# Final layernorm phase rebuilt in batches of four tiles with direct matmuls from the sums, and a PSUM copy of the iota row for the one-hot builds

A Trainium2 kernel in raw Bass, reviewed for correctness before it was run.

## The reference

~~~python
import numpy as np
import jax
import jax.numpy as jnp
def _softmax(x, axis=-1):
    return jax.nn.softmax(x, axis=axis)
def _gelu(x):
    return jax.nn.gelu(x, approximate=True)
def _silu(x):
    return jax.nn.silu(x)
def _sigmoid(x):
    return jax.nn.sigmoid(x)
def _layernorm(x, axis=-1, eps=1e-05):
    m = jnp.mean(x, axis=axis, keepdims=True)
    v = jnp.var(x, axis=axis, keepdims=True)
    return (x - m) / jnp.sqrt(v + eps)
def _scatter_add(tgt, idx, src, axis=0):
    return tgt.at[idx].add(src)
def _segment_sum(src, seg, n):
    return jax.ops.segment_sum(src, seg, n)
kernel_name = 'mk_gnn_resnorm_d2_gnn_r8_118ed0'
def setup_inputs(seed: int=0):
    np.random.seed(seed)
    _w = jnp.asarray
    def _rec_inputs():
        import jax
        import jax.numpy as jnp
        _gk = jax.random.key(seed)
        x = -0.0002117 + 1 * jax.random.normal(jax.random.fold_in(_gk, 1), (6250, 256), jnp.float32)
        _s = jax.random.randint(jax.random.fold_in(_gk, 2), (50000,), 0, 6250, jnp.int32)
        _d = jax.random.randint(jax.random.fold_in(_gk, 3), (50000,), 0, 6250, jnp.int32)
        _loop = jnp.arange(6250, dtype=jnp.int32)
        src = jnp.concatenate([_s, _d, _loop])
        dst = jnp.concatenate([_d, _s, _loop])
        _o = jnp.argsort(dst, stable=True)
        src = src[_o]
        dst = dst[_o]
        edge_weight = jax.random.uniform(jax.random.fold_in(_gk, 13), (106250,), jnp.float32, 0.0, 0.999998)
        edge_weight_n2 = jax.random.uniform(jax.random.fold_in(_gk, 14), (106250,), jnp.float32, 0.0, 0.999998)
        return (x, src, dst, edge_weight, edge_weight_n2)
    x, src, dst, edge_weight, edge_weight_n2 = _rec_inputs()
    def _L0_gnn_setup():
        import jax, jax.numpy as jnp
        import numpy as np
        N_NODES = 12500
        N_EDGES = 100000
        DIM = 256
        EPS = 1e-05
        key = jax.random.key(seed)
        ks = jax.random.split(key, 12)
        H = DIM
        s = 1.0 / np.sqrt(H)
        s2 = 1.0 / np.sqrt(2 * H)
        return {'feat': jax.random.normal(ks[0], (N_NODES, DIM), dtype=jnp.float32), 'src': jax.random.randint(ks[1], (N_EDGES,), 0, N_NODES, dtype=jnp.int32), 'dst': jax.random.randint(ks[2], (N_EDGES,), 0, N_NODES, dtype=jnp.int32), 'iw': jax.random.uniform(ks[3], (N_EDGES,), dtype=jnp.float32), 'ow': jax.random.uniform(ks[4], (N_EDGES,), dtype=jnp.float32), 'gamma': jnp.ones((DIM,), jnp.float32), 'beta': jnp.zeros((DIM,), jnp.float32), 'W_in': jax.random.uniform(ks[5], (H, H), jnp.float32, -s, s), 'b_in': jax.random.uniform(ks[6], (H,), jnp.float32, -s, s), 'W_out': jax.random.uniform(ks[7], (H, H), jnp.float32, -s, s), 'b_out': jax.random.uniform(ks[8], (H,), jnp.float32, -s, s), 'W_x2i': jax.random.uniform(ks[9], (2 * H, 2 * H), jnp.float32, -s2, s2), 'b_x2i': jax.random.uniform(ks[10], (2 * H,), jnp.float32, -s2, s2), 'W_h2h': jax.random.uniform(ks[11], (H, 2 * H), jnp.float32, -s, s)}
    _L0_gnn_all = _L0_gnn_setup()
    _L0_gnn_in = {k: v for k, v in _L0_gnn_all.items() if k in ('gamma', 'beta', 'W_in', 'b_in', 'W_out', 'b_out', 'W_x2i', 'b_x2i', 'W_h2h')}
    del _L0_gnn_all
    def _L1_gnn_setup():
        import jax, jax.numpy as jnp
        import numpy as np
        N = 12500
        E = 400000
        F_IN = 256
        F_OUT = 256
        def _spmm(edge_index, edge_weight, x, n):
            dst, src = (edge_index[0], edge_index[1])
            msg = edge_weight[:, None] * x[src]
            return jax.ops.segment_sum(msg, dst, num_segments=n)
        key = jax.random.key(seed)
        k1, k2, k3, k4, k5 = jax.random.split(key, 5)
        feature = jax.random.normal(k1, (N, F_IN), dtype=jnp.float32)
        edge_index = jax.random.randint(k2, (2, E), 0, N)
        edge_weight = jax.random.uniform(k3, (E,), dtype=jnp.float32)
        stdv = 1.0 / np.sqrt(F_OUT)
        weight = jax.random.uniform(k4, (F_IN, F_OUT), dtype=jnp.float32, minval=-stdv, maxval=stdv)
        bias = jax.random.uniform(k5, (F_OUT,), dtype=jnp.float32, minval=-stdv, maxval=stdv)
        return {'feature': feature, 'edge_weight': edge_weight, 'weight': weight, 'bias': bias, 'edge_index': edge_index, 'mode': 2}
    _L1_gnn_all = _L1_gnn_setup()
    _L1_gnn_in = {k: v for k, v in _L1_gnn_all.items() if k in ('weight', 'bias')}
    del _L1_gnn_all
    return {'x': x, 'src': src, 'dst': dst, 'edge_weight': edge_weight, 'edge_weight_n2': edge_weight_n2, 'L0_gnn_gamma': _L0_gnn_in['gamma'], 'L0_gnn_beta': _L0_gnn_in['beta'], 'L0_gnn_W_in': _L0_gnn_in['W_in'], 'L0_gnn_b_in': _L0_gnn_in['b_in'], 'L0_gnn_W_out': _L0_gnn_in['W_out'], 'L0_gnn_b_out': _L0_gnn_in['b_out'], 'L0_gnn_W_x2i': _L0_gnn_in['W_x2i'], 'L0_gnn_b_x2i': _L0_gnn_in['b_x2i'], 'L0_gnn_W_h2h': _L0_gnn_in['W_h2h'], 'L1_gnn_weight': _L1_gnn_in['weight'], 'L1_gnn_bias': _L1_gnn_in['bias']}
def reference(x, src, dst, edge_weight, edge_weight_n2, L0_gnn_gamma, L0_gnn_beta, L0_gnn_W_in, L0_gnn_b_in, L0_gnn_W_out, L0_gnn_b_out, L0_gnn_W_x2i, L0_gnn_b_x2i, L0_gnn_W_h2h, L1_gnn_weight, L1_gnn_bias):
    import jax
    import jax.numpy as jnp
    def _L0_gnn_ref(feat, src, dst, iw, ow, gamma, beta, W_in, b_in, W_out, b_out, W_x2i, b_x2i, W_h2h):
        import jax, jax.numpy as jnp
        import numpy as np
        N_NODES = 12500
        N_EDGES = 100000
        DIM = 256
        EPS = 1e-05
        N = feat.shape[0]
        num_steps = 1
        mean = jnp.mean(feat, axis=0)
        var = jnp.var(feat, axis=0)
        h = (feat - mean) * jax.lax.rsqrt(var + EPS) * gamma + beta
        for _ in range(num_steps):
            feat_in = h @ W_in + b_in
            feat_out = h @ W_out + b_out
            a_in = jax.ops.segment_sum(feat_in[src] * iw[:, None], dst, num_segments=N)
            a_out = jax.ops.segment_sum(feat_out[dst] * ow[:, None], src, num_segments=N)
            a = jnp.concatenate((a_in, a_out), axis=1)
            xi = a @ W_x2i + b_x2i
            hh = h @ W_h2h
            i_i, i_n = jnp.split(xi, 2, axis=1)
            h_i, h_n = jnp.split(hh, 2, axis=1)
            input_gate = jax.nn.sigmoid(i_i + h_i)
            new_gate = jnp.tanh(i_n + h_n)
            h = new_gate + input_gate * (h - new_gate)
        return h
    def _L1_gnn_ref(feature, edge_weight, weight, bias, edge_index, mode):
        import jax, jax.numpy as jnp
        import numpy as np
        N = 12500
        E = 400000
        F_IN = 256
        F_OUT = 256
        def _spmm(edge_index, edge_weight, x, n):
            dst, src = (edge_index[0], edge_index[1])
            msg = edge_weight[:, None] * x[src]
            return jax.ops.segment_sum(msg, dst, num_segments=n)
        if mode in (1, 2):
            feature = feature - jnp.mean(feature, axis=0, keepdims=True)
        if mode == 2:
            std = jnp.std(feature, axis=0, ddof=1) + 0.0001
            feature = feature / std
        support = _spmm(edge_index, edge_weight, feature, feature.shape[0])
        output = support @ weight
        return output + bias
    edge_index = jnp.stack([src, dst])
    x = _layernorm(x + _L0_gnn_ref(x, src, dst, edge_weight, edge_weight_n2, L0_gnn_gamma, L0_gnn_beta, L0_gnn_W_in, L0_gnn_b_in, L0_gnn_W_out, L0_gnn_b_out, L0_gnn_W_x2i, L0_gnn_b_x2i, L0_gnn_W_h2h), axis=-1)
    x = _layernorm(x + _L1_gnn_ref(x, edge_weight, L1_gnn_weight, L1_gnn_bias, edge_index, 2), axis=-1)
    return x
_drawn_inputs = setup_inputs
def setup_inputs(seed=0):
    import zlib
    import numpy as np
    out = dict(_drawn_inputs(seed))
    spreads = {'L0_gnn_gamma': (1.0, 0.2), 'L0_gnn_beta': (0.0, 0.1)}
    factors = {'L0_gnn_b_x2i': 8.0}
    for name, (base, spread) in spreads.items():
        noise = np.random.default_rng([zlib.crc32(name.encode()), seed]).standard_normal(out[name].shape)
        drawn = base * np.exp(spread * noise) if base else spread * noise
        out[name] = jnp.asarray(drawn.astype(out[name].dtype))
    for name, factor in factors.items():
        out[name] = (out[name] * factor).astype(out[name].dtype)
    return out
~~~

## The kernel before

This version passed the check below.

Parts that the change does not touch are left out, as marked.

~~~python
import concourse.bass as bass
import concourse.mybir as mybir
from contextlib import ExitStack
P = 128
N, D, E = 6250, 256, 106250
NT = -(-N // P)
NTP = NT + 1
FULL = N // P
TAIL = N - FULL * P
CPG = 4
GE = CPG * P
NG = -(-(E // GE + NT) // 8) * 8
NG_PLAIN = -(-(-(-E // GE)) // 8) * 8
NC = NG * CPG
UR = 256
NU = E // UR + NT
RW = 4
SUMS = 258
MW = 260
MROWS = NU * UR + NG * GE - E
SPAN = 6
SPANS = FULL // SPAN
FIRST = 23
GATES = 3
RING = 4
LAST_ROWS = 11
LAST_HOTS = 6
LAST_SUMS = 3
NCH = -(-(E // P + NT) // (4 * CPG)) * 4 * CPG
DEST_BITS = 10
EPS = 1e-5
F32 = mybir.dt.float32
I32 = mybir.dt.int32
ALU = mybir.AluOpType
ACT = mybir.ActivationFunctionType
AX = mybir.AxisListType
# ... lines 37 to 57 left out
def gnn_program(nc, x, src, dst, edge_weight, edge_weight_n2, gamma, beta, w_in, b_in, w_out, b_out,
                w_x2i, b_x2i, w_h2h, w_l1, b_l1, out):
    ctx = ExitStack()
    with ctx:
        def sb(name, shape, dt=F32):
            return ctx.enter_context(nc.sbuf_tensor(name, shape, dt))
        def dram(name, shape, dt=F32):
            return nc.dram_tensor(name, shape, dt, kind="Internal").ap()
        class Semaphores(dict):
            def __missing__(self, name):
                self[name] = ctx.enter_context(nc.semaphore(name))
                return self[name]
        S = Semaphores()
# ... lines 71 to 79 left out
        X_AT = RING * CPG * MW + 2 * NC
        work = sb("work", [P, X_AT + 4160])
        def area(at, shape, dt=F32):
            n = 1
            for d in shape:
# ... lines 85 to 150 left out
        hot = area(hot_at, [2, CPG, P])
        hot_b = [area(hot_at + 1024 + k * GE, [CPG, P]) for k in range(2)] + [v.rearrange("p (a b) -> p a b", b=P) for v in (bio_b, bx_b)]
        hot_w = area(hot_at + 1024, [2, CPG, P])
        tab = area(hot_at + 2048, [2, D])
        place_b = area(hot_at + 2560, [2, GE])
        extra = hot_at + 3584
        cx, cg, ct = (area(extra + a, [n]) for a, n in ((0, D), (D, 3 * D), (4 * D, D)))
        pair = area(hot_at + 2048, [RING, 4, MW])
        gates_in = columns[:, 8 * D:8 * D + GATES * 4 * D].rearrange("p (k n) -> p k n", k=GATES)
        ub, gb = area(2048, [2, 2 * D]), area(3072, [2, 2 * D])
        st = area(hot_at, [2, 4, P])
        node_rows = area(hot_at + 2048, [2, D])
        result = area(3072, [4, D])
        xn, hn = area(hot_at + 1024, [2, D]), area(hot_at + 1536, [2, D])
        shifted = area(hot_at + 1024, [2, 2 * D])
        mean_t = area(hot_at + 2048, [2, P])
        last_hot = [hot[:, k, :, :] for k in range(2)] + [area(hot_at + 2304 + k * GE, [CPG, P]) for k in range(LAST_HOTS - 2)]
        last_rows = [big[:, k, :, 0:D] for k in range(RING)] + [area(hot_at + 2304 + (LAST_HOTS - 2) * GE, [CPG, D])] + [
            columns[:, 4 * NU + k * CPG * D:4 * NU + (k + 1) * CPG * D].rearrange("p (j d) -> p j d", d=D)
            for k in range(LAST_ROWS - RING - 1)]
        xs, xt = area(X_AT, [RING, 2 * D]), area(X_AT + 3904, [D])
        shift_t, bio_t, w_t = area(X_AT + 2048, [2, P]), area(X_AT + 2304, [4, P]), area(X_AT + 2880, [8, P])
        const_row = xs[0:1, 2:4, :]
        in_sums = node_a[:, :, :].rearrange("p t d -> p (t d)").rearrange("p (k n) -> p k n", k=2)
        low_tiles = NTP // 2
        in_w_row = flat_c[0:1, low_tiles * MW:low_tiles * MW + NTP * P]
        in_w = sb("in_w", [P, NT])
        const_b = area(0, [2, 2 * D])
        def hot_flat(h):
            return hot[:, h, :, :].rearrange("p a b -> p (a b)")
        def halves(v):
            return v.rearrange("p (k n) -> p k n", k=2)
        def bank(name, n=1):
            return ctx.enter_context(nc.psum_tensor(name, [P, n * 2 * D], F32))
        ps, two_banks = [bank(f"ps{i}") for i in range(6)], bank("ps67", 2)
        ps += [two_banks[:, k * 2 * D:(k + 1) * 2 * D] for k in range(2)]
        picked = two_banks[:, 0:NC]
        def tile_of(table, t, d=D):
            return table[:, bass.ds(t, 1), 0:d].rearrange("p o d -> p (o d)")
        def row_view(v):
# ... lines 191 to 193 left out
        PLAIN, ALL = NG_PLAIN // RING, NG // RING
        PAIRS = NU // 2
        PAIRS_T = PAIRS // (PLAIN - FIRST)
        PACKED = NTP // 2
        LOW_BITS, WIN_BITS = 13, 6
        RANKED = 1 + (PACKED + 1) // 2
        BASES_T = 6
        LAST = NCH // CPG
        LAST_TURNS = LAST // RING
        LOADS_W = 11 * 16
        STATS = FULL // 2 + 1
        SUMMED = FULL // (2 * RING)
        SQUARED = SUMMED + 1 + FULL // 4
        SHIFTS = SQUARED + 5
        XPAIRS = FULL // 2
        X_SHIFT = 1 + XPAIRS // RING
        PREP = RANKED + 1
        block = ctx.enter_context(nc.Block())
        @block.sync
        def _(sp):
            sp.wait_ge(S["pads_set"], 1)
            full2 = (E - P * GE) // GE
            even = full2 // 16 * 16
            for a, to, loaded in edges:
                v = to.rearrange("p (h q) -> p h q", h=2)
                rows = a[0:(P + full2) * GE].rearrange("(g q) -> g q", q=GE)
                sp.dma_start(v[:, 0, :], rows[0:P, :]).then_inc(S[loaded], 16)
                sp.dma_start(v[0:even, 1, :], rows[P:P + even, :]).then_inc(S[loaded], 16)
            sp.wait_ge(S["flagged"], 1)
            general = nc.sync.value_load(flag[0:1, 0:1], min_val=0, max_val=1)
# ... lines 224 to 253 left out
            for w in range(NTP):
                r = nc.sync.value_load(fill_row[0:1, w:w + 1], min_val=0, max_val=NU * UR)
                sp.dma_start(messages[bass.ds(r, UR), :].rearrange("(p j) c -> p j c", p=P),
                             zeros[:, :, :].broadcast_to([P, UR // P, MW])).then_inc(S["zero_rows"], 16)
            sp.wait_ge(S["const_made"], 1)
            sp.dma_start(const_rows.rearrange("(o k) n -> o (k n)", o=1), const_row.rearrange("p k n -> p (k n)")).then_inc(S["const_moved"], 16)
# ... lines 260 to 262 left out
            def out_loads(g, s):
# ... lines 264 to 266 left out
                sp.dma_start(place_b[:, s % 2, :],
                             row_view(place_row[bass.ds(g * GE, GE)]).broadcast_to([P, GE])).then_inc(S[f"out_load{s % 2}"], 16)
            def out_turn(i):
                for s in range(RING):
# ... lines 271 to 316 left out
            sp.dma_start(const_b.rearrange("p k n -> p (k n)"),
                         const_rows.rearrange("(o k) n -> o (k n)", o=1).broadcast_to([P, 4 * D])).then_inc(S["const_moved"], 16)
            def x1_store(k, n=SPAN):
                sp.wait_ge(S["x1_made"], k * SPAN + n)
                sp.dma_start(x1_table[bass.ds(k * (SPAN * P), n * P), :].rearrange("(t p) d -> p t d", p=P),
                             node_c[:, bass.ds(k * SPAN, n), 0:D]).then_inc(S["x1_stored"], 16)
            for t in range(3 * SPAN):
                gates_load(t, t % GATES)
            with sp.Fori(3, SPANS) as i:
                for s in range(SPAN):
                    gates_load(SPAN * i + s, s % GATES)
                    if s == SPAN - 1:
                        x1_store(i - 3)
            gates_load(FULL, 0)
            for k in range(SPANS - 3, SPANS - 1):
                x1_store(k)
            x1_store(SPANS - 1, SPAN + 1)
            sp.wait_ge(S["x1_stored"], 16 * SPANS)
            sp.sem_inc(S["x1_ready"], 1)
            def result_store(t, s):
                sp.wait_ge(S["result"], t + 1)
                if isinstance(t, int) and t == FULL:
                    for lo, hi in ((0, TAIL // 16 * 16), (TAIL // 16 * 16, TAIL)):
                        sp.dma_start(out[FULL * P + lo:FULL * P + hi, :], result[lo:hi, s, :]).then_inc(S[f"result_stored{s}"], 16)
                else:
                    sp.dma_start(out[bass.ds(t * P, P), :], result[:, s, :]).then_inc(S[f"result_stored{s}"], 16)
            over_tiles(sp, result_store, turn=4)
            sp.wait_ge(S["result_stored0"], 16 * (FULL // 4 + 2))
            for s in range(1, 4):
                sp.wait_ge(S[f"result_stored{s}"], 16 * (FULL // 4))
            sp.wait_ge(S["zero_rows"], 16 * NTP)
        @block.gpsimd
        def _(pool):
            link = Chain(pool, S["constants"])
            nc.gpsimd.memset(ones[:, :], 1.0)
            link(nc.gpsimd.memset(ident[:, :], 0.0))
            link(nc.gpsimd.affine_select(out=ident[:, :], in_=ident[:, :], compare_op=ALU.not_equal, fill=1.0,
                                         base=0, pattern=[[-1, P]], channel_multiplier=1))
            link(nc.gpsimd.affine_select(out=upper[:, :], in_=ones[:, :], compare_op=ALU.is_gt, fill=0.0,
                                         base=0, pattern=[[1, P]], channel_multiplier=-1))
            nc.gpsimd.memset(zeros[:, :, :], 0.0)
            nc.gpsimd.memset(eps_c[:, :], EPS)
# ... lines 359 to 361 left out
            nc.gpsimd.iota(iota_w[:, :], [[1, NTP]], base=0, channel_multiplier=0,
                           allow_small_or_imprecise_dtypes=True).then_inc(S["constants"], 2)
            nc.gpsimd.memset(node_a[:, :, :], 0.0).then_inc(S["constants"], 1)
            pool.wait_ge(S["flagged"], 1)
            general = nc.gpsimd.value_load(flag[0:1, 0:1], min_val=0, max_val=1)
            with pool.If(general):
                pool.wait_ge(S["re_cleared"], 16 * (NG // 16))
                with pool.Fori(0, NC // RING) as i:
                    pool.wait_ge(S["re_staged"], i + 1)
                    pool.sem_inc(S["may"], 1)
                    for j in range(RING):
                        nc.gpsimd.indirect_dma_start(
                            out=records, out_offset=bass.IndirectOffsetOnAxis(ap=stage[:, j, 0:1], axis=0),
                            in_=rec_put[:, j, :], in_offset=None, bounds_check=NG * GE - 1, oob_is_err=False).then_inc(S["re_put"], 16)
            def gather(table, tag, lo, hi):
                with pool.Fori(lo, hi) as i:
                    for s in range(RING):
# ... lines 379 to 386 left out
            gather(x, "in", 0, FIRST)
            def scatter(lo, hi):
                with pool.Fori(lo, hi) as i:
                    for s in range(RING):
# ... lines 391 to 406 left out
            def x_and_new(t, s):
# ... lines 408 to 410 left out
                new = gb[:, s % 2, D:2 * D]
                nc.gpsimd.tensor_tensor(hn[:, s % 2, :], gates_in[:, s % GATES, 2 * D:3 * D], new, ALU.subtract).then_inc(S["hn_made"], 1)
                nc.gpsimd.tensor_tensor(xn[:, s % 2, :], new, gates_in[:, s % GATES, 3 * D:4 * D], ALU.add).then_inc(S["xn_made"], 1)
                y = tile_of(node_c, t)
# ... lines 415 to 418 left out
                pool.sem_inc(S["may"], 1)
                nc.gpsimd.tensor_tensor(y, y, xn[:, s % 2, :], ALU.add).then_inc(S["e_y"], 1)
            over_tiles(pool, x_and_new, turn=SPAN)
            pool.wait_ge(S["x1_ready"], 1)
# ... lines 423 to 435 left out
        def _(act):
# ... lines 437 to 498 left out
            act.wait_ge(S["prep_mm"], 2)
            nc.scalar.activation(bio_t, ps[1][:, :].rearrange("p (k n) -> p k n", k=4), ACT.Copy).then_inc(S["prep_out"], 1)
            scale_turn(PREP + 3)
            act.wait_ge(S["prep_mm"], 3)
# ... lines 503 to 508 left out
            def out_turn(i, tiles):
                for s in range(RING):
# ... lines 511 to 519 left out
                    if s == 0 and tiles:
                        act.wait_ge(S["c_turned"], i + 1)
                        need(act, S["c_mm"], i)
                        nc.scalar.activation(ct, ps[6][:, 0:D], ACT.Copy).then_inc(S["c_out"], 1)
            act.wait_ge(S["slots_ready"], 1)
            out_turn(0, True)
# ... lines 526 to 532 left out
            def keep(q, k, n):
# ... lines 534 to 538 left out
                for u in range(2):
                    need(act, S["back_kept"], 2 * q + u)
                    nc.scalar.activation(back_id[:, bass.ds(to[u], 2)], pair[:, k, 2 * u:2 * u + 2, D + 3], ACT.Copy)
                    nc.scalar.activation(back[:, bass.ds(to[u], 2), :], pair[:, k, 2 * u:2 * u + 2, D + 1:D + 3],
                                         ACT.Copy).then_inc(S["back_kept"], 1)
            act.wait_ge(S["back_load0"], 16)
            act.sem_inc(S["may"], 1)
            nc.scalar.activation(back_id[:, 2 * NU - NT:2 * NU], zeros[:, 0, 0:NT], ACT.Copy)
            nc.scalar.activation(back[:, 2 * NU - NT:2 * NU, :].rearrange("p c k -> p (c k)"), zeros[:, 0, 0:2 * NT],
                                 ACT.Copy).then_inc(S["back_cleared"], 1)
            act.wait_ge(S["back_cleared"], 1)
            with act.Fori(0, PLAIN - FIRST) as i:
# ... lines 551 to 560 left out
            def gates_step(t, s):
                r = 1 - s
                if is_tile(t):
                    need(act, S["e_turned"], t - 1)
                    act.sem_inc(S["may"], 1)
                    nc.scalar.activation(node_rows[:, s, :], tile_of(node_c, t), ACT.Copy).then_inc(S["e_rows"], 1)
                if is_tile(t - 1):
                    need(act, S["e_mm"], t - 2)
                    nc.scalar.activation(st[:, r, 0:2, :], in_sums[:, :, bass.ds((t - 1) * P, P)], ACT.Copy)
                    act.wait_ge(S["e_turned"], t)
                    nc.scalar.activation(st[:, r, 2:4, :], halves(ps[r][:, 0:D]), ACT.Copy).then_inc(S["e_out"], 1)
                if is_tile(t - 3):
                    act.wait_ge(S["gate_sums"], t - 2)
# ... lines 574 to 576 left out
                    nc.scalar.activation(gb[:, r, D:2 * D], ub[:, r, D:2 * D], ACT.Tanh).then_inc(S["gates_made"], 1)
                    nc.scalar.activation(in_sums[:, :, bass.ds((t - 3) * P, P)], halves(zeros[:, 0, 0:D]), ACT.Copy).then_inc(S["in_cleared"], 1)
            def deviation(k, n=SPAN):
                act.wait_ge(S["y_stats"], k + 1)
                act.sem_inc(S["may"], 1)
                nc.scalar.activation(rstd_all[:, bass.ds(k * SPAN, n)], mv_all[:, bass.ds(k * SPAN, n), 1], ACT.Sqrt,
                                     bias=eps_c[:, :]).then_inc(S["y_dev"], 1)
            for t in range(2 * SPAN):
                gates_step(t, t % 2)
# ... lines 586 to 593 left out
                    deviation(SPANS - 2)
            deviation(SPANS - 1, SPAN + 1)
            def square_pair(k, s, p=P, n=2):
                act.wait_ge(S["x1_shifted"], k + 1)
                act.sem_inc(S["may"], 1)
                nc.scalar.activation(shifted[0:p, s, 0:n * D], shifted[0:p, s, 0:n * D], ACT.Square).then_inc(S["x1_sq"], 1)
            for i in range(0, FULL // 4):
                for s in range(2):
                    square_pair(2 * i + s, s)
            square_pair(FULL // 2, 0, TAIL, 1)
            act.wait_ge(S["d_var"], 1)
            nc.scalar.activation(scale_b[:, :], scale_b[:, :], ACT.Sqrt).then_inc(S["d_var"], 1)
            act.wait_ge(S["second_done"], 1)
            def second_step(t, s):
                if is_tile(t):
                    act.wait_ge(S["e_mm"], NT + t - 1)
                    act.sem_inc(S["may"], 1)
                    nc.scalar.activation(st[:, s % 2, 0:2, :], halves(tile_of(node_a, t)), ACT.Copy).then_inc(S["e_out"], 1)
                if is_tile(t - 3):
                    r = (s - 3) % 4
                    act.wait_ge(S["e_mv"], NT + t - 2)
                    need(act, S["result"], t - 6)
                    act.sem_inc(S["may"], 1)
                    nc.scalar.activation(rstd[:, r, :], mv[:, r, 1:2], ACT.Sqrt, bias=eps_c[:, :]).then_inc(S["l_dev"], 1)
            over_tiles(act, second_step, 3, lag=7, turn=4)
        @block.tensor
        def _(pe):
            pe.wait_ge(S["constants"], 5)
            pe.wait_ge(S["widest"], 1)
            nc.tensor.matmul(ps[6][:, 0:1], ones[:, :], widest[:, :], start=True, stop=True).then_inc(S["widest"], 1)
            def place_sums(ready, done):
                pe.wait_ge(ready, 1)
                nc.tensor.matmul(ps[6][:, 0:NTP], upper[:, :], cnt[:, :], start=True, stop=True)
                nc.tensor.matmul(ps[7][:, 0:NTP], ones[:, :], cnt[:, :], start=True, stop=True).then_inc(done, 1)
            pe.wait_ge(S["flagged"], 1)
            general = nc.tensor.value_load(flag[0:1, 0:1], min_val=0, max_val=1)
            pe.wait_ge(S["weight_loaded"], 16 * 8)
# ... lines 631 to 640 left out
            pe.wait_ge(S["edges_final"], 1)
            def turn(to, v, half, turned):
                for j in range(CPG):
                    last = nc.tensor.transpose(to[:, j * P:(j + 1) * P], by_chunk(v)[:, half, j, :], ident[:, :])
# ... lines 645 to 669 left out
            def x_sum(i, s):
                pe.wait_ge(S[f"xs_loaded{s}"], 16 * i)
                nc.tensor.matmul(ps[0][:, :], ones[:, :], xs[:, s, :], start=isinstance(i, int) and s == 0, stop=False).then_inc(S["x_used"], 1)
            def x_square_sum(i, s):
                pe.wait_ge(S["x_sq"], RING * (i - X_SHIFT) + s - 1)
# ... lines 675 to 803 left out
            def gates_step(t, s):
# ... lines 805 to 810 left out
                if is_tile(t - 1):
                    r = 1 - s
                    pe.wait_ge(S["e_out"], t)
                    need(pe, S["gate_sums"], t - 2)
                    for k in range(4):
                        last = nc.tensor.matmul(ps[2 + r][:, :], st[:, r, k, :], wx[:, k, :], start=k == 0, stop=k == 3)
                    last.then_inc(S["e_mm"], 1)
            over_tiles(pe, gates_step, 1)
            def x1_sums(i, s):
# ... lines 820 to 822 left out
            def last_x1_sum():
                nc.tensor.matmul(ps[6][:, 0:D], ones[0:TAIL, :], node_c[0:TAIL, FULL, 0:D], start=False, stop=True).then_inc(S["x1_sum"], 1)
            def pair_sum(k, s, first=False):
                pe.wait_ge(S["x1_sq"], k + 1)
# ... lines 827 to 858 left out
            pe.wait_ge(S["d_var"], 3)
            for k in range(2):
                nc.tensor.transpose(ps[6][:, k * P:(k + 1) * P], mean_b[:, k * P:(k + 1) * P], ident[:, :])
                last = nc.tensor.transpose(ps[7][:, k * P:(k + 1) * P], scale_b[:, k * P:(k + 1) * P], ident[:, :])
            last.then_inc(S["d_turned"], 1)
            second_turn(SQUARED + 3)
            pe.wait_ge(S["w1_scaled"], 1)
            for k in range(2):
                last = nc.tensor.matmul(ps[7][:, 0:D], mean_t[:, k, :], w1[:, k, :], start=k == 0, stop=k == 1)
            last.then_inc(S["shift_mm"], 1)
            for i in range(SQUARED + 4, LAST_TURNS):
                second_turn(i)
            def second_step(t, s):
                if is_tile(t):
                    pe.wait_ge(S["e_out"], NT + t + 1)
                    pe.wait_ge(S["e_y"], NT + t - 1)
                    for k in range(2):
                        last = nc.tensor.matmul(ps[2 + s][:, 0:D], st[:, s, k, :], w1[:, k, :], start=k == 0, stop=k == 1)
                    last.then_inc(S["e_mm"], 1)
            over_tiles(pe, second_step)
        @block.vector
        def _(dve):
            link = Chain(dve, S["dve_chain"])
            V = nc.vector
            V.memset(raw_si[:, GE:2 * GE], NT * P)
            V.memset(raw_di[:, GE:2 * GE], N - 1)
            V.memset(raw[2][:, GE:2 * GE], 0.0)
            V.memset(raw[3][:, GE:2 * GE], 0.0)
            link(V.memset(xs[0:1, 0, 0:1], 0.0))
            dve.sem_inc(S["pads_set"], 1)
            dve.wait_ge(S["ends_loaded"], 16 * 8)
            V.tensor_copy(raw[0], raw_si)
# ... lines 891 to 1009 left out
            def x_shift(i, s):
                def run():
                    dve.wait_ge(S[f"xs_loaded{s}"], 16 * (i - X_SHIFT + XPAIRS // RING + 1))
                    mean = mean_b[:, :].rearrange("p (o d) -> p o d", o=1).broadcast_to([P, 2, D])
                    v = xs[:, s, :].rearrange("p (t d) -> p t d", t=2)
                    V.tensor_tensor(v, v, mean, ALU.subtract).then_inc(S["x_shifted"], 1)
                return run
            def x_shift_last():
                dve.wait_ge(S["x_sq_used"], XPAIRS - RING + 1)
                V.tensor_tensor(xs[0:TAIL, 0, 0:D], xt[0:TAIL, :], mean_b[0:TAIL, :], ALU.subtract).then_inc(S["x_shifted"], 1)
            def x_variance():
                dve.wait_ge(S["x_sq_used"], XPAIRS + 1)
# ... lines 1022 to 1038 left out
                V.tensor_tensor(bio_b, bio_b, ps[1][:, :], ALU.add)
                V.tensor_tensor(bx_b, bx_b, ps[2][:, :], ALU.add)
                for k in range(2):
                    last = V.tensor_scalar(wh[:, k, :], wh[:, k, :], dev[:, k:k + 1], None, ALU.mult)
                link(last)
                dve.sem_inc(S["biases"], 1)
            def scale_product(c):
                dve.wait_ge(S["prep_mm"], 3 + c)
                for k in range(2):
                    last = V.tensor_scalar(wx[:, 2 * c + k, :], ps[1 + 2 * k][:, :], dev[:, k:k + 1], None, ALU.mult)
                link(last)
                dve.sem_inc(S["w_scaled"], 1)
            def hot_in(g, s):
                need(dve, S["in_mm"], g - 1)
                V.tensor_tensor(hot[:, s % 2, :, :], iota[:, :].rearrange("p (o n) -> p o n", o=1).broadcast_to([P, CPG, P]),
                                place[:, bass.ds(g * CPG, CPG)].rearrange("p (c o) -> p c o", o=1).broadcast_to([P, CPG, P]),
                                ALU.is_equal).then_inc(S["in_hot"], 1)
            def two_lows(i, s):
                v = V.value_load(low_two[0:1, bass.ds(2 * i + s // 2, 1)], min_val=0, max_val=((N - P) << LOW_BITS) + N - P)
                return [(v & ((1 << LOW_BITS) - 1)).with_bounds(min_val=0, max_val=N - P),
                        (v >> LOW_BITS).with_bounds(min_val=0, max_val=N - P)]
            def add_in(g, s, low):
                dve.wait_ge(S["in_mm"], g + 1)
                need(dve, S["in_added"], g)
                o = in_sums[:, :, bass.ds(low, P)]
                V.tensor_tensor(o, o, halves(ps[4 + s % 2][:, 0:D]), ALU.add).then_inc(S["in_added"], 1)
            def in_turn(i, beside=(), first=False, last=False):
                for s in range(RING):
# ... lines 1067 to 1080 left out
                    for step in steps[1:]:
                        step()
            def in_start(lo):
                dve.sem_inc(S["may"], 1)
                for s in range(RING):
                    stage_in(lo * RING + s, s)
            def in_end(hi):
                add_in(hi * RING - 1, RING - 1, two_lows(hi - 1, 2)[1])
            def rank_steps(k):
# ... lines 1090 to 1200 left out
            in_end(FIRST)
            dve.wait_ge(S["in_added"], RING * FIRST)
            dve.wait_ge(S["base_chain"], 2 * NTP + 1)
            def turn_slots(lo, hi):
                a, m, h = slot[:, lo:hi], mask_i[:, lo:hi], scan_i[:, lo:hi]
                link(V.tensor_copy(a, rank[:, lo:hi]))
# ... lines 1207 to 1253 left out
            for i in range(n):
                V.memset(node_c[:, i * low_tiles // n:(i + 1) * low_tiles // n, :], 0.0).then_inc(S["sums_zeroed"], 1)
                out_turn(NT + i, False)
            with dve.If(general):
                with dve.Fori(PLAIN, ALL) as i:
                    out_turn(i, False)
                dve.wait_ge(S["w_added"], NG)
            dve.wait_ge(S["w_added"], NG_PLAIN)
            dve.sem_inc(S["w_summed"], 1)
            dve.wait_ge(S["w_turned"], 1)
            V.tensor_copy(in_w[:, :], ps[6][:, 0:NT])
            V.memset(node_c[:, low_tiles:NTP, :], 0.0).then_inc(S["sums_zeroed"], 1)
            for k in range(RING):
                dve.wait_ge(S[f"sent{k}"], 16 * CPG * PLAIN)
            with dve.If(general):
                for k in range(RING):
                    dve.wait_ge(S[f"sent{k}"], 16 * CPG * ALL)
            dve.wait_ge(S["sums_zeroed"], n + 1)
            def hot_back(q, k, n):
                dve.wait_ge(S[f"back_load{k}"], 16 * n)
                need(dve, S["back_mm"], 2 * (q - RING + 1))
                V.tensor_tensor(hot_b[k], iota[:, :].rearrange("p (o n) -> p o n", o=1).broadcast_to([P, CPG, P]),
                                pair[:, k, :, D + 2:D + 3].broadcast_to([P, CPG, P]), ALU.is_equal).then_inc(S["back_hot"], 1)
            def windows(n, of, table=four_wins):
                v = V.value_load(table[0:1, bass.ds(n, 1)], min_val=0, max_val=1 << (4 * WIN_BITS))
                return [((v >> (WIN_BITS * u)) & ((1 << WIN_BITS) - 1)).with_bounds(min_val=0, max_val=NT) for u in of]
            def add_back(q, k, u, w):
                dve.wait_ge(S["back_mm"], 2 * q + u + 1)
                need(dve, S["back_added"], 2 * q + u)
                o = tile_of(node_c, w, SUMS)
                V.tensor_tensor(o, o, ps[2 * (k % 2) + u][:, 0:SUMS], ALU.add).then_inc(S["back_added"], 1)
            def both_turn(i, first=False, last=False):
                for s in range(RING):
                    g, m = RING * (FIRST + i) + s, 2 * s
# ... lines 1288 to 1292 left out
                            add_back(q - 2, (m - 2) % RING, u, wins[u])
                    hot_back(q + 1, (m + 1) % RING, 2 * i + (m + 1) // RING + 1)
                    if lag:
                        for u in range(2):
                            add_back(q - 1, (m - 1) % RING, u, wins[2 + u])
                    if s % 2 == 0:
                        lows = two_lows(FIRST + i, s)
                    add_in(g, s, lows[s % 2])
                    if not last:
                        dve.sem_inc(S["may"], 1)
                        stage_in(g + RING, s)
                    if not (last and s == RING - 1):
                        hot_in(g + 1, (s + 1) % RING)
                    if not (last and m + 1 == PAIRS_T - 1):
                        hot_back(q + 2, (m + 2) % RING, 2 * i + (m + 2) // RING + 1)
            in_start(FIRST)
            hot_in(RING * FIRST, 0)
            hot_back(0, 0, 1)
            both_turn(0, first=True)
            with dve.Fori(1, PLAIN - FIRST - 1) as i:
                both_turn(i)
            both_turn(PLAIN - FIRST - 1, last=True)
            wins = windows(NU // 4 - 1, range(4))
            for n in range(4):
                add_back(PAIRS - 2 + n // 2, RING - 2 + n // 2, n % 2, wins[n])
            with dve.If(general):
                in_start(PLAIN)
                in_turn(PLAIN, first=True)
                with dve.Fori(PLAIN + 1, ALL - 1) as i:
# ... lines 1322 to 1328 left out
            dve.wait_ge(S["const_moved"], 32)
            def stats(y, t, s):
                dve.wait_ge(S["e_y"], t + 1)
                need(dve, S["e_mv"], t - 1)
                dve.sem_inc(S["may"], 1)
                V.bn_stats(bn6[:, s, :], y).then_inc(S["e_bn"], 1)
            def mean_var(t, s):
                dve.wait_ge(S["e_bn"], t + 1)
                need(dve, S["mv_kept"], t - 1)
                dve.sem_inc(S["may"], 1)
                V.bn_aggr(mv[:, s, :], bn6[:, s, :]).then_inc(S["e_mv"], 1)
            def gates_step(t, s):
                r = 1 - s
                if is_tile(t - 1):
                    chain = Chain(dve, S["u_chain"], 2 * (t - 1))
                    dve.wait_ge(S["e_mm"], t)
                    need(dve, S["gates_made"], t - 2)
                    dve.sem_inc(S["may"], 1)
# ... lines 1347 to 1354 left out
                if is_tile(t - 5):
                    dve.wait_ge(S["e_mv"], t - 4)
                    V.tensor_scalar(mv_all[:, bass.ds(t - 5, 1), :].rearrange("p a d -> p (a d)"), mv[:, r, :], 0.0, None,
                                    ALU.add).then_inc(S["mv_kept"], 1)
# ... lines 1359 to 1365 left out
            def normalise(t):
                V.tensor_scalar(tile_of(node_c, t), tile_of(node_c, t), mv_all[:, bass.ds(t, 1), 0], rstd_all[:, bass.ds(t, 1)],
                                ALU.subtract, ALU.mult).then_inc(S["x1_made"], 1)
            def inverse(k, n=SPAN):
                dve.wait_ge(S["y_dev"], k + 1)
                dve.sem_inc(S["may"], 1)
                r = rstd_all[:, bass.ds(k * SPAN, n)]
                V.reciprocal(r, r).then_inc(S["y_rstd"], 1)
            def kept(n):
                dve.wait_ge(S["mv_kept"], n)
# ... lines 1376 to 1421 left out
            def shift_pair(k, s):
                need(dve, S["x1_sq_used"], k - 1)
                mean = mean_b[:, :].rearrange("p (o d) -> p o d", o=1).broadcast_to([P, 2, D])
                V.tensor_tensor(shifted[:, s, :].rearrange("p (t d) -> p t d", t=2), node_c[:, bass.ds(2 * k, 2), 0:D], mean,
                                ALU.subtract).then_inc(S["x1_shifted"], 1)
            def shift_last(k, s):
                dve.wait_ge(S["x1_sq_used"], k - 1)
                V.tensor_tensor(shifted[0:TAIL, s, 0:D], node_c[0:TAIL, FULL, 0:D], mean_b[0:TAIL, :],
                                ALU.subtract).then_inc(S["x1_shifted"], 1)
            def variance():
                dve.wait_ge(S["x1_sq_used"], STATS)
# ... lines 1433 to 1450 left out
            def add_shift(t, n):
                bias = b1_b[:, :].rearrange("p (o d) -> p o d", o=1).broadcast_to([P, n, D])
                o = node_c[:, bass.ds(t, n), 0:D]
                V.tensor_tensor(o, o, bias, ALU.add).then_inc(S["x1_biased"], 1)
                dve.wait_ge(S["x1_biased"], 3 * (t // 2 if isinstance(t, int) else now[0] - SHIFTS) + 1)
                for u in range(n):
                    o = tile_of(node_c, t + u)
                    V.scalar_tensor_tensor(o, mean_b[:, :], node_c[:, bass.ds(t + u, 1), D + 1], o, ALU.mult, ALU.add).then_inc(S["x1_biased"], 1)
            def hot_second(g):
                need(dve, S["second_mm"], g - LAST_HOTS + 1)
# ... lines 1461 to 1502 left out
            keep_shift()
            second_turn(SQUARED + 4)
            for i in range(SHIFTS, SHIFTS + FULL // 2):
                now[0] = i
                add_shift(2 * (i - SHIFTS), 2)
                second_turn(i)
            add_shift(FULL, 1)
            for i in range(SHIFTS + FULL // 2, LAST_TURNS - 1):
                second_turn(i)
            second_turn(LAST_TURNS - 1)
            dve.wait_ge(S["x1_biased"], 3 * (FULL // 2) + 2)
            dve.sem_inc(S["second_done"], 1)
            def second_step(t, s):
                r, two = (s - 1) % 2, (s - 2) % 4
                if is_tile(t - 4):
                    dve.wait_ge(S["l_dev"], t - 3)
                    V.reciprocal(rstd[:, s, :], rstd[:, s, :]).then_inc(S["l_rstd"], 1)
                if is_tile(t - 1):
                    y = tile_of(node_c, t - 1)
                    dve.wait_ge(S["e_mm"], NT + t)
                    V.tensor_tensor(y, y, ps[2 + r][:, 0:D], ALU.add).then_inc(S["e_y"], 1)
                if is_tile(t - 2):
                    stats(tile_of(node_c, t - 2), NT + t - 2, two % 2)
                if is_tile(t - 4):
                    need(dve, S[f"result_stored{s}"], 16 * ((t - 4) // 4) if isinstance(t, int) else 16 * (now[0] - 1))
                    dve.wait_ge(S["l_rstd"], t - 3)
                    V.tensor_scalar(result[:, s, :], tile_of(node_c, t - 4), mv[:, s, 0:1], rstd[:, s, :],
                                    ALU.subtract, ALU.mult).then_inc(S["result"], 1)
                if is_tile(t - 2):
                    dve.wait_ge(S["e_bn"], NT + t - 1)
                    need(dve, S["result"], t - 5)
                    dve.sem_inc(S["may"], 1)
                    V.bn_aggr(mv[:, two, :], bn6[:, two % 2, :]).then_inc(S["e_mv"], 1)
            for t in range(8):
                second_step(t, t % 4)
            with dve.Fori(2, FULL // 4) as i:
                now[0] = i
                for s in range(4):
                    second_step(4 * i + s, s)
            for t in range(FULL, FULL + 5):
                second_step(t, t % 4)
_INS = ["x", "src", "dst", "edge_weight", "edge_weight_n2", "L0_gnn_gamma", "L0_gnn_beta", "L0_gnn_W_in",
        "L0_gnn_b_in", "L0_gnn_W_out", "L0_gnn_b_out", "L0_gnn_W_x2i", "L0_gnn_b_x2i", "L0_gnn_W_h2h",
        "L1_gnn_weight", "L1_gnn_bias"]
def kernel(**inputs):
    import numpy as _np
    import concourse.bacc as _bacc
    from concourse import mybir as _mybir
    from concourse.bass_utils import run_bass_kernel_spmd as _run
    nc = _bacc.Bacc("TRN2", target_bir_lowering=False, num_devices=1)
    arrays, args = {}, []
    for name in _INS:
        a = _np.ascontiguousarray(inputs[name])
        arrays[f"in_{name}"] = a
        args.append(nc.dram_tensor(f"in_{name}", a.shape, _mybir.dt.from_np(a.dtype), kind="ExternalInput").ap())
    args.append(nc.dram_tensor("out_0", (N, D), _mybir.dt.float32, kind="ExternalOutput").ap())
# ... lines 1559 to 1562 left out
~~~

## The change

The last phase (second linear layer, residual add, layernorm, store) is unrolled. TensorE reads the transposed sums in `node_a` directly and rotates over all eight PSUM banks, so ScalarE no longer stages them. Statistics go into `mv_all`. Deviation, reciprocal and a negated scaled mean are made once per four tiles, then ScalarE normalises with one `Identity` activation per tile and SP stores four tiles in one DMA. Separately, the one-hot compares in the combined in/back turns read the iota row from PSUM bank 7, so that VectorE has only one SBUF input beside GpSimd's work.

~~~diff
--- before.py
+++ after.py
@@ -159,9 +159,9 @@
         gates_in = columns[:, 8 * D:8 * D + GATES * 4 * D].rearrange("p (k n) -> p k n", k=GATES)
         ub, gb = area(2048, [2, 2 * D]), area(3072, [2, 2 * D])
         st = area(hot_at, [2, 4, P])
         node_rows = area(hot_at + 2048, [2, D])
-        result = area(3072, [4, D])
+        result = area(0, [2 * RING, D])
         xn, hn = area(hot_at + 1024, [2, D]), area(hot_at + 1536, [2, D])
         shifted = area(hot_at + 1024, [2, 2 * D])
         mean_t = area(hot_at + 2048, [2, P])
         last_hot = [hot[:, k, :, :] for k in range(2)] + [area(hot_at + 2304 + k * GE, [CPG, P]) for k in range(LAST_HOTS - 2)]
@@ -174,8 +174,9 @@
         in_sums = node_a[:, :, :].rearrange("p t d -> p (t d)").rearrange("p (k n) -> p k n", k=2)
         low_tiles = NTP // 2
         in_w_row = flat_c[0:1, low_tiles * MW:low_tiles * MW + NTP * P]
         in_w = sb("in_w", [P, NT])
+        neg_mean = in_w
         const_b = area(0, [2, 2 * D])
         def hot_flat(h):
             return hot[:, h, :, :].rearrange("p a b -> p (a b)")
         def halves(v):
@@ -207,8 +208,11 @@
         SHIFTS = SQUARED + 5
         XPAIRS = FULL // 2
         X_SHIFT = 1 + XPAIRS // RING
         PREP = RANKED + 1
+        BATCHES = -(-NT // RING)
+        def batch(b):
+            return range(b * RING, min((b + 1) * RING, NT))
         block = ctx.enter_context(nc.Block())
         @block.sync
         def _(sp):
             sp.wait_ge(S["pads_set"], 1)
@@ -332,19 +336,19 @@
                 x1_store(k)
             x1_store(SPANS - 1, SPAN + 1)
             sp.wait_ge(S["x1_stored"], 16 * SPANS)
             sp.sem_inc(S["x1_ready"], 1)
-            def result_store(t, s):
-                sp.wait_ge(S["result"], t + 1)
-                if isinstance(t, int) and t == FULL:
+            for b in range(BATCHES):
+                t, r = b * RING, b % 2 * RING
+                sp.wait_ge(S["result"], b + 1)
+                if b < BATCHES - 1:
+                    sp.dma_start(out[t * P:(t + RING) * P, :].rearrange("(t p) d -> p t d", p=P),
+                                 result[:, r:r + RING, :]).then_inc(S[f"result_stored{b % 2}"], 16)
+                else:
                     for lo, hi in ((0, TAIL // 16 * 16), (TAIL // 16 * 16, TAIL)):
-                        sp.dma_start(out[FULL * P + lo:FULL * P + hi, :], result[lo:hi, s, :]).then_inc(S[f"result_stored{s}"], 16)
-                else:
-                    sp.dma_start(out[bass.ds(t * P, P), :], result[:, s, :]).then_inc(S[f"result_stored{s}"], 16)
-            over_tiles(sp, result_store, turn=4)
-            sp.wait_ge(S["result_stored0"], 16 * (FULL // 4 + 2))
-            for s in range(1, 4):
-                sp.wait_ge(S[f"result_stored{s}"], 16 * (FULL // 4))
+                        sp.dma_start(out[t * P + lo:t * P + hi, :], result[lo:hi, r, :]).then_inc(S[f"result_stored{b % 2}"], 16)
+            sp.wait_ge(S["result_stored0"], 16 * (BATCHES // 2 + 2))
+            sp.wait_ge(S["result_stored1"], 16 * (BATCHES // 2))
             sp.wait_ge(S["zero_rows"], 16 * NTP)
         @block.gpsimd
         def _(pool):
             link = Chain(pool, S["constants"])
@@ -602,21 +606,24 @@
                     square_pair(2 * i + s, s)
             square_pair(FULL // 2, 0, TAIL, 1)
             act.wait_ge(S["d_var"], 1)
             nc.scalar.activation(scale_b[:, :], scale_b[:, :], ACT.Sqrt).then_inc(S["d_var"], 1)
-            act.wait_ge(S["second_done"], 1)
-            def second_step(t, s):
-                if is_tile(t):
-                    act.wait_ge(S["e_mm"], NT + t - 1)
-                    act.sem_inc(S["may"], 1)
-                    nc.scalar.activation(st[:, s % 2, 0:2, :], halves(tile_of(node_a, t)), ACT.Copy).then_inc(S["e_out"], 1)
-                if is_tile(t - 3):
-                    r = (s - 3) % 4
-                    act.wait_ge(S["e_mv"], NT + t - 2)
-                    need(act, S["result"], t - 6)
-                    act.sem_inc(S["may"], 1)
-                    nc.scalar.activation(rstd[:, r, :], mv[:, r, 1:2], ACT.Sqrt, bias=eps_c[:, :]).then_inc(S["l_dev"], 1)
-            over_tiles(act, second_step, 3, lag=7, turn=4)
+            def last_deviation(b):
+                act.wait_ge(S["e_mv"], NT + batch(b)[-1] + 1)
+                act.sem_inc(S["may"], 1)
+                ts = slice(batch(b)[0], batch(b)[-1] + 1)
+                nc.scalar.activation(rstd_all[:, ts], mv_all[:, ts, 1], ACT.Sqrt, bias=eps_c[:, :]).then_inc(S["l_dev"], 1)
+            def last_normalise(b):
+                act.wait_ge(S["l_rstd"], b + 1)
+                need(act, S[f"result_stored{b % 2}"], b // 2 * 16)
+                act.sem_inc(S["may"], 1)
+                for t in batch(b):
+                    last = nc.scalar.activation(result[:, t % (2 * RING), :], node_c[:, t, 0:D], ACT.Identity,
+                                                bias=neg_mean[:, t:t + 1], scale=rstd_all[:, t:t + 1])
+                last.then_inc(S["result"], 1)
+            for b in range(BATCHES):
+                last_deviation(b)
+                last_normalise(b)
         @block.tensor
         def _(pe):
             pe.wait_ge(S["constants"], 5)
             pe.wait_ge(S["widest"], 1)
@@ -867,16 +874,15 @@
                 last = nc.tensor.matmul(ps[7][:, 0:D], mean_t[:, k, :], w1[:, k, :], start=k == 0, stop=k == 1)
             last.then_inc(S["shift_mm"], 1)
             for i in range(SQUARED + 4, LAST_TURNS):
                 second_turn(i)
-            def second_step(t, s):
-                if is_tile(t):
-                    pe.wait_ge(S["e_out"], NT + t + 1)
-                    pe.wait_ge(S["e_y"], NT + t - 1)
-                    for k in range(2):
-                        last = nc.tensor.matmul(ps[2 + s][:, 0:D], st[:, s, k, :], w1[:, k, :], start=k == 0, stop=k == 1)
-                    last.then_inc(S["e_mm"], 1)
-            over_tiles(pe, second_step)
+            pe.wait_ge(S["second_done"], 1)
+            for t in range(NT):
+                if t >= 8:
+                    pe.wait_ge(S["e_y"], NT + t - 7)
+                for k in range(2):
+                    last = nc.tensor.matmul(ps[t % 8][:, 0:D], node_a[:, t, k * P:(k + 1) * P], w1[:, k, :], start=k == 0, stop=k == 1)
+                last.then_inc(S["e_mm"], 1)
         @block.vector
         def _(dve):
             link = Chain(dve, S["dve_chain"])
             V = nc.vector
@@ -1047,11 +1053,11 @@
                 for k in range(2):
                     last = V.tensor_scalar(wx[:, 2 * c + k, :], ps[1 + 2 * k][:, :], dev[:, k:k + 1], None, ALU.mult)
                 link(last)
                 dve.sem_inc(S["w_scaled"], 1)
-            def hot_in(g, s):
+            def hot_in(g, s, numbers=iota):
                 need(dve, S["in_mm"], g - 1)
-                V.tensor_tensor(hot[:, s % 2, :, :], iota[:, :].rearrange("p (o n) -> p o n", o=1).broadcast_to([P, CPG, P]),
+                V.tensor_tensor(hot[:, s % 2, :, :], numbers[:, :].rearrange("p (o n) -> p o n", o=1).broadcast_to([P, CPG, P]),
                                 place[:, bass.ds(g * CPG, CPG)].rearrange("p (c o) -> p c o", o=1).broadcast_to([P, CPG, P]),
                                 ALU.is_equal).then_inc(S["in_hot"], 1)
             def two_lows(i, s):
                 v = V.value_load(low_two[0:1, bass.ds(2 * i + s // 2, 1)], min_val=0, max_val=((N - P) << LOW_BITS) + N - P)
@@ -1268,12 +1274,14 @@
             with dve.If(general):
                 for k in range(RING):
                     dve.wait_ge(S[f"sent{k}"], 16 * CPG * ALL)
             dve.wait_ge(S["sums_zeroed"], n + 1)
+            iota_ps = ps[7][:, 0:P]
+            link(V.tensor_copy(iota_ps, iota[:, :]))
             def hot_back(q, k, n):
                 dve.wait_ge(S[f"back_load{k}"], 16 * n)
                 need(dve, S["back_mm"], 2 * (q - RING + 1))
-                V.tensor_tensor(hot_b[k], iota[:, :].rearrange("p (o n) -> p o n", o=1).broadcast_to([P, CPG, P]),
+                V.tensor_tensor(hot_b[k], iota_ps[:, :].rearrange("p (o n) -> p o n", o=1).broadcast_to([P, CPG, P]),
                                 pair[:, k, :, D + 2:D + 3].broadcast_to([P, CPG, P]), ALU.is_equal).then_inc(S["back_hot"], 1)
             def windows(n, of, table=four_wins):
                 v = V.value_load(table[0:1, bass.ds(n, 1)], min_val=0, max_val=1 << (4 * WIN_BITS))
                 return [((v >> (WIN_BITS * u)) & ((1 << WIN_BITS) - 1)).with_bounds(min_val=0, max_val=NT) for u in of]
@@ -1301,13 +1309,13 @@
                     if not last:
                         dve.sem_inc(S["may"], 1)
                         stage_in(g + RING, s)
                     if not (last and s == RING - 1):
-                        hot_in(g + 1, (s + 1) % RING)
+                        hot_in(g + 1, (s + 1) % RING, iota_ps)
                     if not (last and m + 1 == PAIRS_T - 1):
                         hot_back(q + 2, (m + 2) % RING, 2 * i + (m + 2) // RING + 1)
             in_start(FIRST)
-            hot_in(RING * FIRST, 0)
+            hot_in(RING * FIRST, 0, iota_ps)
             hot_back(0, 0, 1)
             both_turn(0, first=True)
             with dve.Fori(1, PLAIN - FIRST - 1) as i:
                 both_turn(i)
@@ -1511,37 +1519,30 @@
                 second_turn(i)
             second_turn(LAST_TURNS - 1)
             dve.wait_ge(S["x1_biased"], 3 * (FULL // 2) + 2)
             dve.sem_inc(S["second_done"], 1)
-            def second_step(t, s):
-                r, two = (s - 1) % 2, (s - 2) % 4
-                if is_tile(t - 4):
-                    dve.wait_ge(S["l_dev"], t - 3)
-                    V.reciprocal(rstd[:, s, :], rstd[:, s, :]).then_inc(S["l_rstd"], 1)
-                if is_tile(t - 1):
-                    y = tile_of(node_c, t - 1)
-                    dve.wait_ge(S["e_mm"], NT + t)
-                    V.tensor_tensor(y, y, ps[2 + r][:, 0:D], ALU.add).then_inc(S["e_y"], 1)
-                if is_tile(t - 2):
-                    stats(tile_of(node_c, t - 2), NT + t - 2, two % 2)
-                if is_tile(t - 4):
-                    need(dve, S[f"result_stored{s}"], 16 * ((t - 4) // 4) if isinstance(t, int) else 16 * (now[0] - 1))
-                    dve.wait_ge(S["l_rstd"], t - 3)
-                    V.tensor_scalar(result[:, s, :], tile_of(node_c, t - 4), mv[:, s, 0:1], rstd[:, s, :],
-                                    ALU.subtract, ALU.mult).then_inc(S["result"], 1)
-                if is_tile(t - 2):
+            def last_scale(b):
+                ts = slice(batch(b)[0], batch(b)[-1] + 1)
+                dve.wait_ge(S["l_dev"], b + 1)
+                dve.sem_inc(S["may"], 1)
+                link(V.reciprocal(rstd_all[:, ts], rstd_all[:, ts]))
+                V.scalar_tensor_tensor(neg_mean[:, ts], mv_all[:, ts, 0], -1.0, rstd_all[:, ts], ALU.mult, ALU.mult).then_inc(S["l_rstd"], 1)
+            for t in range(NT + 5):
+                if t < NT:
+                    dve.wait_ge(S["e_mm"], NT + t + 1)
+                    V.tensor_tensor(node_c[:, t, 0:D], node_c[:, t, 0:D], ps[t % 8][:, 0:D], ALU.add).then_inc(S["e_y"], 1)
+                if 0 <= t - 1 < NT:
+                    dve.wait_ge(S["e_y"], NT + t)
+                    dve.wait_ge(S["e_mv"], NT + t - 2)
+                    V.bn_stats(bn6[:, (t - 1) % 2, :], node_c[:, t - 1, 0:D]).then_inc(S["e_bn"], 1)
+                if 0 <= t - 2 < NT:
                     dve.wait_ge(S["e_bn"], NT + t - 1)
-                    need(dve, S["result"], t - 5)
                     dve.sem_inc(S["may"], 1)
-                    V.bn_aggr(mv[:, two, :], bn6[:, two % 2, :]).then_inc(S["e_mv"], 1)
-            for t in range(8):
-                second_step(t, t % 4)
-            with dve.Fori(2, FULL // 4) as i:
-                now[0] = i
-                for s in range(4):
-                    second_step(4 * i + s, s)
-            for t in range(FULL, FULL + 5):
-                second_step(t, t % 4)
+                    V.bn_aggr(mv_all[:, t - 2, :], bn6[:, (t - 2) % 2, :]).then_inc(S["e_mv"], 1)
+                if t >= 7 and t % RING == 3 and t < NT + 3:
+                    last_scale(t // RING - 1)
+                if t == NT + 4:
+                    last_scale(BATCHES - 1)
 _INS = ["x", "src", "dst", "edge_weight", "edge_weight_n2", "L0_gnn_gamma", "L0_gnn_beta", "L0_gnn_W_in",
         "L0_gnn_b_in", "L0_gnn_W_out", "L0_gnn_b_out", "L0_gnn_W_x2i", "L0_gnn_b_x2i", "L0_gnn_W_h2h",
         "L1_gnn_weight", "L1_gnn_bias"]
 def kernel(**inputs):
~~~

## The check

The check is the build for the chip, then a run in the instruction-level simulator with its race detector on. The run must end, and the outputs must be finite and agree with the reference within bounds. The ways it can end:

A. it passes
B. a data race: two accesses to the same memory (SBUF, PSUM or DRAM) that nothing orders, a PSUM bank conflict among them
C. a semaphore race: a wait that different increments can meet, or an increment or clear that is not ordered with a wait and can change what the wait sees
D. deadlock or hang: instructions wait on each other for ever, whether the build finds the cycle, the simulator stops, or the run times out
E. NaN or inf turns up in an output or on the way
F. wrong values: finite, but they differ from the reference by more than the check allows
G. a read of memory that was never written or still holds another tile's data, or an access out of bounds
H. the build refuses the kernel: no space, an operand or instruction that the hardware rules do not allow, or a check of the builder such as low-precision accumulation
I. the chip stops the program with an error

## The review, before the run

**`second_done` and the first eight matmuls (least trust).** PE now waits only on `second_done`, then writes banks 0..7 and reads `node_a` tiles 0..7.
- Before, ACT took that wait, and PE wrote only banks 2 and 3.
- The visible wait before the increment is `x1_biased` at 3*24+2 = 74. That covers `add_shift`, not the last adds into `node_a`.
- The draining of those adds must lie inside the hidden `second_turn(LAST_TURNS - 1)`. If it does not, DVE could still be reading a sums bank that PE overwrites.
- The old ACT read of `node_a` relied on the same signal and passed. The file elsewhere waits for completion before a `sem_inc` (`w_added`, `in_added`). Probably safe.

**Bank rotation.** For t>=8 PE waits for `e_y` at NT+t-7, which is the add of tile t-8, the last user of bank t%8. DVE waits for `e_mm` at NT+t+1. The gates phase leaves both counters at 49. ACT does not touch PSUM here. Safe.

**Operand layout.** `halves(tile_of(node_a, t))` put columns k*128..k*128+127 into `st[:, s, k, :]`. The new `node_a[:, t, k * P:(k + 1) * P]` is the same block, in fp32. Safe.

**Statistics.** `bn_stats` of tile t-1 waits for `e_y` at NT+t, its own add. It also waits for `e_mv` at NT+t-2, the aggregate of tile t-3, which used the same `bn6` slot. At t=1 that is only 48, but gates already waited for 49. `bn_aggr` waits for `e_bn` at NT+t-1, its own tile. Correct.

**Batches.** BATCHES is 13. `last_scale` runs at t=7,11,...,51 for b=0..11 and at t=53 for b=12. Tile 4b+3 is aggregated at t=4b+5, before the scale at t=4b+7. Tile 48 is aggregated at t=50. ACT alternates deviation and normalise, so `l_dev` reaches b+1 without needing anything later from DVE. No cycle.

**In-place `rstd_all`.** ACT writes it, then `l_dev`. DVE takes the reciprocal, `link` waits, and the product is formed before `l_rstd`. ACT then reads. These calls are in unrolled code, so the Python count of `link` matches execution.

**`result` ring.** It occupies work columns 0..2047, where `const_b` and the first two `big` slots were.
- The last readers of the two `big` slots are PE's second-turn matmuls, which precede `e_mm`, then `e_y`, `e_mv`, `l_dev` and `l_rstd`; `const_b` was last read by VectorE in the gates phase, before its `l_rstd`. The alias is ordered.
- Batch b waits for 16*(b//2) on its parity, the store of batch b-2.
- Final counts: parity 0 has six full stores plus two tail stores = 128 = 16*(6+2). Parity 1 has six = 96. Both match.
- Only the last activation of a batch increments `result`. The file already uses this in-order pattern, in the `back_kept` and `e_out` pairs.

**`neg_mean = in_w`.** It has 49 columns, enough. The second layer's weight sums come from `node_c[..., D+1]`, so `in_w` appears dead after gates. `mv_all` and `rstd_all` also look dead after x1 normalisation. Their placement is hidden, a small risk.

**`iota_ps` in bank 7.** Back sums use `ps[2 * (k % 2) + u]`, banks 0..3. In sums use `ps[4 + s % 2]`, banks 4 and 5. `in_w` has already been copied out of bank 6. Bank 7 looks free during `both_turn`. The copy follows the `sent` waits and is linked before use. The general path keeps the SBUF iota. The Trainium skill's PSUM page allows one PSUM tensor input per VectorE instruction and fp32 writes; both hold. Hidden PE lines could touch bank 7, but nothing visible does.

**Shapes and numerics.** The argument order of `scalar_tensor_tensor` matches `add_shift`. `y*rstd - mean*rstd` in fp32 is the same normalisation up to rounding. The ScalarE page allows per-partition pointers for both bias and scale. The tail stores rows 0..95 and 96..105 of slot 0, and 48%8 = 0 agrees. `bn_stats` lost the `may` increment that preceded it; no visible code waits on `may`.

A 0.76, B 0.11, C 0.02, D 0.03, E 0.01, F 0.03, G 0.01, H 0.03, I 0.00

Forecast: A.

## The result

The version passed the check. It also gave the right result on a Trainium2 chip.

## Which parts matter

Each of these was run through the same check:

- the change without its part at lines 606 to 878 (from `act.wait_ge(S["second_done"], 1)`) of the kernel before: read memory that it had not written, or went out of bounds ("RuntimeError: Attempt to read data for sbuf tensor mv (id: 56) accessed memory that's uninitialized")
- the change without its part at lines 1309 to 1543 (from `hot_in(RING * FIRST, 0)`) of the kernel before: failed with a data race ("PsumBankConflict: PSUM bank conflict (core 0): DVE READ(ps2) and the earlier PE WRITE(ps2) both use PSUM bank 2, partitions 0-31, and nothing orders them: the earlier instruction is PE instruction #6746 and engine DVE is only synchronized with PE instructions through #6742. Two engines may not access one 2048-byte PSUM bank within the same 32-partition quadrant at the same time, reads included and whether or not their bytes overlap (here partitions 0-127 on PE and 0-127 on DVE): the bank is one single-ported RAM per partition and the hardware does not ar")

## Why

The full version passed with the race detector on, so every conflict it met was ordered. Two of its parts were each taken back alone, and both runs failed. That shows which pieces of the last phase must stay together.

**The bank rotation and its readers.** PE writes tile t to `ps[t % 8][:, 0:D]`, and VectorE adds from `ps[t % 8][:, 0:D]` after `dve.wait_ge(S["e_mm"], NT + t + 1)`. The other direction is `if t >= 8: pe.wait_ge(S["e_y"], NT + t - 7)`, which is the add of tile t-8, the last reader of that bank. Both counters stand at 49 after the gates phase.

The run without lines 1309 to 1543 puts back the old VectorE loop, which reads only `ps[2 + r]`, beside the new PE loop. Its conflict names bank 2, PE instruction #6746, and synchronisation through #6742. PE issues two matmuls per tile and has no wait before tile 8. If #6742 is the second matmul of tile 0, then #6746 is the second matmul of tile 2. That fits a read of bank 2 for tile 0 while PE already writes tile 2 there.

In the full version tile 2 goes to the same bank, but tile 0 goes to bank 0. The next writer of bank 2 is tile 10, and it waits for the add of tile 2.

**The statistics' home.** VectorE now aggregates into `mv_all[:, t - 2, :]`, and ScalarE takes the root from `mv_all[:, ts, 1]`. The run without lines 606 to 878 puts back the old PE loop and the old ScalarE loop, which reads `mv[:, r, 1:2]` with r from 0 to 3. It stopped on an uninitialised read of `mv`. The gates code that is printed reads `mv` at `r = 1 - s`, which points to slots 0 and 1, and the loop that wrote slots 2 and 3 is gone. Slot 2 is therefore the likely first bad read; the message names only the tensor.

**Batch timing.** Tile 4b+3 is aggregated on trip t = 4b+5, and `last_scale(b)` runs on trip 4b+7. For b = 12, tile 48 is aggregated on trip 50 and scaled on trip 53. ScalarE waits for `e_mv` at `NT + batch(b)[-1] + 1`, which VectorE has already issued by then.

Moving the scale to trip 4b+4 would hang. VectorE would wait for `l_dev` on that trip, ahead of the aggregate on trip 4b+5 that ScalarE needs before it can give `l_dev`. This was not run.

**The `bn6` slots.** `bn_stats` of tile t-1 waits for `e_mv` at `NT + t - 2`, the aggregate of tile t-3, which read the same slot.

**The result ring.** Eight slots hold two batches. `need(act, S[f"result_stored{b % 2}"], b // 2 * 16)` waits for the store of batch b-2. Parity 0 ends at six full stores plus two tail stores, 128 = 16*(6+2). Parity 1 ends at 96. A wait for one store fewer would let ScalarE overwrite rows still being stored. This was not run.

The ring covers work columns 0 to 2047, shared with `const_b`. ScalarE first writes it after `l_rstd`, which follows `e_mm` and so follows PE's earlier matmuls.

**Start of the phase.** PE reads `node_a` after `pe.wait_ge(S["second_done"], 1)`. The printed wait before that increment is for `x1_biased`, which does not cover the last adds into `node_a`. What drains the last adds into `node_a` is in lines left out; the clean pass shows only that some order is there.

**Iota in bank 7.** The back sums use banks 0 to 3 and the in sums use banks 4 and 5. `link(V.tensor_copy(iota_ps, iota[:, :]))` completes before use. No run isolates this piece: the second partial run also put back `iota` in the call `hot_in(RING * FIRST, 0)`, but its conflict is on bank 2.

## On a chip

The run on a Trainium2 chip gave the right result, so for that run the values are settled there too, but no timing is shown. The Trainium skill's SBUF page says that a VectorE instruction with two SBUF inputs contends with a GpSimd instruction that reads SBUF; whether moving iota to PSUM saved time rests on nothing shown.

## The review in hindsight

The forecast was right. One step that had to hold was the bank count: "For t>=8 PE waits for `e_y` at NT+t-7, which is the add of tile t-8, the last user of bank t%8." The partial run that kept the new PE loop with the old VectorE reads failed because the two loops no longer used the same bank for a tile; no run tested the wait for `e_y` by itself.

The batch count also held: tile 4b+3 is aggregated on trip 4b+5 and scaled on trip 4b+7, and the store counts end at 128 and 96.

The place given least trust, the work behind `second_done`, caused no failure. The review said rightly that the printed wait does not cover the last adds into `node_a` and that what drains them lies in hidden lines. It leaned partly on the old version having passed with the same signal. That is sound for the `node_a` reads but says less about PE's new use of all eight banks, as the old PE loop wrote only banks 2 to 3 there by the printed operand `st[:, s, k, :]` and its two slots. The clean pass closes that, not the argument.

## What to carry to other kernels

When a producer's rotation over PSUM banks is widened, check that the consumer uses the same index and that the producer waits for the consumer of the same bank one full rotation back. The partial run that mixed an eight-bank writer with a two-bank reader ended in a bank conflict. When a statistic moves to another buffer, follow every reader on every engine: the run that left one reader on the old buffer stopped on memory that had not been written.
